# A change to a kernel

A Trainium2 kernel in raw Bass. Each change is traced through the code before it is run; then its result is given, and at the end why.

## The inputs

From the reference program:

~~~python
kernel_name = 'mk_vit_tower_postln_d2_tok_img768_r4_a0de96'
~~~

The reference program's inputs, by name, type and shape:

~~~text
x: float32 [64, 3, 96, 96]
L0_tok_ln_weight: float32 [3840]
L0_tok_ln_bias: float32 [3840]
L0_tok_proj_weight: float32 [192, 3840]
L0_tok_proj_bias: float32 [192]
L0_attn_dw_w: float32 [192, 1, 9]
L0_attn_pw_w: float32 [12, 16, 16]
L0_attn_pw_b: float32 [192]
L0_attn_ak_w: float32 [12, 9, 16]
L0_attn_ak_b: float32 [108]
L0_attn_pt_w: float32 [192, 192]
L0_attn_pt_b: float32 [192]
L0_ffn_gate_w: float32 [8, 192]
L0_ffn_w1: float32 [8, 512, 192]
L0_ffn_w2: float32 [8, 192, 512]
L0_ffn_w3: float32 [8, 512, 192]
L0_ffn_ws1: float32 [512, 192]
L0_ffn_ws2: float32 [192, 512]
L0_ffn_ws3: float32 [512, 192]
L1_attn_w_qkv: float32 [2304, 192]
L1_attn_w_out: float32 [192, 768]
L1_attn_b_out: float32 [192]
L1_attn_scale: float32 [12]
L1_ffn_ln_gamma: float32 [192]
L1_ffn_ln_beta: float32 [192]
L1_ffn_router_w: float32 [192, 8]
L1_ffn_w1: float32 [8, 192, 768]
L1_ffn_w2: float32 [8, 768, 192]
~~~

## The kernel

This version passes the check below. Parts that the changes do not touch are left out, as marked.

~~~python
import numpy as np
from contextlib import ExitStack
import concourse.bass as bass
from concourse import mybir
F32 = mybir.dt.float32
F16 = mybir.dt.float16
BF16 = mybir.dt.bfloat16
I32 = mybir.dt.int32
ALU = mybir.AluOpType
ACT = mybir.ActivationFunctionType
AX = mybir.AxisListType.X
P = 128
B, C, IMG, PATCH = 64, 3, 96, 16
GRID = IMG // PATCH
L = GRID * GRID
T = B * L
NT = T // P
D = 192
DB = D - P
WS = 256.0
SHIFTS = 5
PD = PATCH * PATCH * SHIFTS * C
CLASSES = ((5, 294), (5, 294), (4, 168), (3, 12), (1, 192))
KR = sum(n for _, n in CLASSES)
KC, NK = 120, KR // 120
EPS = 1e-5
# ... lines 27 to 32 left out
E = 8
# ... lines 34 to 36 left out
NM = INNER // P
PAIR = 2 * L
# ... lines 39 to 42 left out
RING = 6
ROW = D + 2
AHEAD = 2
class Chain:
    def __init__(self, eng, sem):
        self.eng, self.sem, self.n = eng, sem, 0
    def link(self, ins):
        self.n += 1
        ins.then_inc(self.sem, 1)
        self.eng.wait_ge(self.sem, self.n)
def rows(ap, n):
    return ap.rearrange("(a n) -> a n", a=1).to_broadcast([n, ap.shape[0]])
def five(nc, out, xh, xl, ah, al, b):
    nc.tensor.matmul(out, xh[:, 0], ah, start=True, stop=False)
    nc.tensor.matmul(out, xl[:, 0], ah, start=False, stop=False)
    nc.tensor.matmul(out, xh[:, 0], al, start=False, stop=False)
    nc.tensor.matmul(out, xh[:, 1], b, start=False, stop=False)
    return nc.tensor.matmul(out, xl[0:DB, 1], b[0:DB], start=False, stop=True)
# ... lines 61 to 75 left out
def pairs(eng, n, step):
    with eng.Fori(0, n // 2) as i:
        for u in range(2):
            step(2 * i + u, u, i)
# ... lines 80 to 94 left out
def scope(nc, ctx, tag):
    sb = lambda n, s, d=F32: ctx.enter_context(nc.sbuf_tensor(tag + n, s, d))
    ps = lambda n, s, d=F32: ctx.enter_context(nc.psum_tensor(tag + n, s, d))
    def sem(n):
        SPENT.append(nc.alloc_semaphore(tag + n))
        return SPENT[-1]
    return sb, ps, sem
def patch_projection(nc, dr, h, ident):
    ctx = ExitStack()
    with ctx:
        sb, pst, sem = scope(nc, ctx, "pp_")
        x = [sb(f"x{u}", [P, KR]) for u in range(2)]
        xh, xl = sb("xh", [KC, 2, NK, P], F16), sb("xl", [KC, 2, NK, P], F16)
# ... lines 108 to 117 left out
        st = sb("st", [P, NT, len(CLASSES) * 6])
        mv = sb("mv", [P, NT, 2])
        rstd = sb("rstd", [P, NT])
# ... lines 121 to 125 left out
        link = sem("link")
        ones_set, wsum_done, sums_done, centred, w_hi, w_ready = (
            sem(n) for n in ("ones_set", "wsum_done", "sums_done", "centred", "w_hi", "w_ready"))
        x_transposed, x_counted, hi_done, lo_done, xs_free, mm_done, acc_free = (
            sem(n) for n in ("x_transposed", "x_counted", "hi_done", "lo_done", "xs_free", "mm_done", "acc_free"))
        var_done, std_done = sem("var_done"), sem("std_done")
        block = ctx.enter_context(nc.Block())
        @block.sync
        def _(sp):
            sp.dma_start(wl[:], dr["tok_w"]).then_inc(w_in, 16)
            for u in range(2):
                sp.dma_start(x[u][:], dr["x"][u]).then_inc(x_in[u], 16)
            def load(t, u, i):
                sp.wait_ge(x_transposed, t + 1)
                sp.wait_ge(x_counted, t + 1)
                sp.dma_start(x[u][:], dr["x"][t + 2]).then_inc(x_in[u], 16)
            pairs(sp, NT - 2, load)
        @block.gpsimd
        def _(pool):
            nc.gpsimd.memset(ones[:], 1.0).then_inc(ones_set, 1)
        @block.scalar
        def _(act):
            act.sem_inc(acc_free, AHEAD)
            for dst, name in ((lnw, "tok_lnw"), (lnb, "tok_lnb"), (negmult, "tok_negmult")):
                act.dma_start(dst[:], dr[name]).then_inc(small_in, 16)
            act.dma_start(pbias[:], dr["tok_b"].rearrange("(a n) -> a n", a=1)).then_inc(small_in, 16)
            act.dma_start(cw[:], rows(dr["tok_class"], P)).then_inc(small_in, 16)
            act.wait_ge(centred, 1)
            nc.scalar.activation(wh[:], wsum[:], ACT.Copy, scale=WS).then_inc(w_hi, 1)
            def split_hi(t, u, i):
                act.wait_ge(x_transposed, t + 1)
                act.wait_ge(mm_done, t + 1)
                nc.scalar.activation(xh[:, u], xt[u][:].rearrange("p (k q) -> p k q", k=NK), ACT.Copy).then_inc(hi_done, 1)
            def evacuate(t, u, i):
                act.wait_ge(mm_done, t + 1 + AHEAD)
                nc.scalar.activation(h[:, t, 0:D], acc[u][:, 0:D], ACT.Copy, scale=1.0 / WS).then_inc(acc_free, 1)
            skewed(act, NT, split_hi, evacuate)
            act.wait_ge(var_done, 1)
            nc.scalar.activation(rstd[:], rstd[:], ACT.Sqrt).then_inc(std_done, 1)
        @block.vector
        def _(dve):
            ch = Chain(dve, link)
            dve.sem_inc(lo_done, AHEAD)
# ... lines 169 to 179 left out
            nc.vector.engine_nop().then_inc(wsum_done, 1)
# ... lines 181 to 188 left out
            nc.vector.scalar_tensor_tensor(wlo[:], wsum[:], WS, wh[:], ALU.mult, ALU.subtract).then_inc(w_ready, 1)
            def count(t, u, i):
# ... lines 191 to 196 left out
                dve.wait_ge(hi_done, t + 1)
                dve.wait_ge(mm_done, t + 1)
                nc.vector.tensor_tensor(xl[:, u], xt[u][:].rearrange("p (k q) -> p k q", k=NK), xh[:, u],
                                        ALU.subtract).then_inc(lo_done, 1)
            pairs(dve, NT, count)
            dve.wait_ge(lo_done, NT + AHEAD)
# ... lines 203 to 206 left out
            nc.vector.tensor_scalar(rstd[:], mv[:, :, 1], EPS, None, ALU.add).then_inc(var_done, 1)
            dve.wait_ge(std_done, 1)
            dve.wait_ge(acc_free, NT + AHEAD)
            ch.link(nc.vector.reciprocal(rstd[:], rstd[:]))
            for t in range(NT):
                nc.vector.scalar_tensor_tensor(h[:, t, 0:D], h[:, t, 0:D], rstd[:, t:t + 1], bias[:], ALU.mult, ALU.add)
        @block.tensor
        def _(pe):
            pe.sem_inc(mm_done, AHEAD)
            pe.wait_ge(ones_set, 1)
            pe.wait_ge(wsum_done, 1)
            for k in range(NK):
                nc.tensor.matmul(ps[:, 0:D], ones[:], wsum[:, k, :], start=(k == 0), stop=(k == NK - 1))
            nc.tensor.matmul(ps2[:, 0:D], ones[:], bsum[:], start=True, stop=False)
            nc.tensor.matmul(ps2[:, 0:D], ones[0:1, :], pbias[:], start=False, stop=True).then_inc(sums_done, 1)
            pe.wait_ge(w_ready, 1)
            def transpose(t, u, i):
                pe.wait_ge(x_in[u], 16 * (i + 1))
                pe.wait_ge(lo_done, t + 1)
                for k in range(NK):
                    ins = nc.tensor.transpose(xt[u][:, k * P:(k + 1) * P], x[u][:, k * KC:(k + 1) * KC], ident[:])
                ins.then_inc(x_transposed, 1)
            def project(t, u, i):
                pe.wait_ge(lo_done, t + 1 + AHEAD)
                pe.wait_ge(acc_free, t + 1)
                for a, b in ((xh, wh), (xl, wh), (xh, wlo)):
                    for k in range(NK):
                        ins = nc.tensor.matmul(acc[u][:, 0:D], a[:, u, k, :], b[:, k, :],
# ... lines 235 to 305 stand in the diff
        sb, pst, sem = scope(nc, ctx, "dc_")
        xa, xb = sb("xa", [P, NTP, P]), sb("xb", [P, HTP, P])
        ca, cb = sb("ca", [P, NT, P]), sb("cb", [P, HT, P])
        csh, csl = sb("csh", [P, NT + HT, P], F16), sb("csl", [P, NT + HT, P], F16)
        wdw, wpb = sb("wdw", [P, 2, K]), sb("wpb", [P, 2])
        wst = sb("wst", [P, 2 * P + 2 * HA * K + 2 * D])
        wh, wl = (sb(n, [P, 2 * P + 2 * HA * K + 2 * D], F16) for n in ("wh", "wl"))
        akb, ptb = sb("akb", [P, H * K]), sb("ptb", [P, D])
# ... lines 314 to 317 left out
        pw = [pst(f"pw{u}", [P, 512]) for u in range(2)]
        pk = [pst(f"pk{u}", [P, 512]) for u in range(2)]
        pv = [pst(f"pv{u}", [P, 512]) for u in range(2)]
        w_in, bias_in, w_hi, w_ready, link, plink = (sem(n) for n in ("w_in", "bias_in", "w_hi", "w_ready", "link", "plink"))
        x_ready, edges, conv_done, pw_done, ca_done, c_hi, c_lo = (
            sem(n) for n in ("x_ready", "edges", "conv_done", "pw_done", "ca_done", "c_hi", "c_lo"))
        k_done, k_out, v_done, v_out, centred, exp_done, halo, prod_done, prod_used = (
            sem(n) for n in ("k_done", "k_out", "v_done", "v_out", "centred", "exp_done", "halo", "prod_done", "prod_used"))
# ... lines 326 to 328 left out
        block = ctx.enter_context(nc.Block())
        @block.sync
        def _(sp):
            sp.dma_start(wst[:], dr["dc_w"]).then_inc(w_in, 16)
            sp.dma_start(wdw[:], dr["dc_dw"]).then_inc(bias_in, 16)
            sp.dma_start(wpb[:], dr["dc_pwb"]).then_inc(bias_in, 16)
            sp.dma_start(akb[:], rows(dr["dc_akb"], P)).then_inc(bias_in, 16)
            sp.dma_start(ptb[:], rows(dr["dc_ptb"], P)).then_inc(bias_in, 16)
            sp.wait_ge(v_out, NT + AHEAD)
            sp.wait_ge(edges, 1)
            with nc.allow_non_contiguous_dma(reason="rows of other partitions"):
                sp.dma_start(v[1:P:2, 0:PAD, :], v[0:P:2, NT:NT + PAD, :]).then_inc(halo, 16)
                sp.dma_start(v[0:P:2, NT + PAD:NTP, :], v[1:P:2, PAD:2 * PAD, :]).then_inc(halo, 16)
        @block.gpsimd
        def _(pool):
# ... lines 344 to 357 left out
            nc.gpsimd.tensor_tensor(xb[DB:P, HT + PAD:HTP, even], xh[DB:P, 1, 0:PAD, odd], xl[DB:P, 1, 0:PAD, odd], ALU.add).then_inc(x_ready, 1)
            pool.wait_ge(x_ready, 1)
            for n, (g, t0) in enumerate(CH):
# ... lines 361 to 363 left out
                nc.gpsimd.tensor_tensor(csl[:, o:o + 3, :], c[:, t0:t0 + 3, :], csh[:, o:o + 3, :], ALU.subtract).then_inc(c_lo, 1)
            for k in range(K):
# ... lines 366 to 368 left out
                nc.gpsimd.tensor_tensor(h[:], h[:], prod[k % 2][:], ALU.add).then_inc(prod_used, 1)
        @block.scalar
        def _(act):
            act.sem_inc(v_out, AHEAD)
            act.wait_ge(w_in, 16)
            nc.scalar.activation(wh[:], wst[:], ACT.Copy, scale=WS).then_inc(w_hi, 1)
            for n, (g, t0) in enumerate(CH):
                act.wait_ge(ca_done, n + 1)
                c = (ca, cb)[g]
                o = NT * g + t0
                nc.scalar.activation(csh[:, o:o + 3, :], c[:, t0:t0 + 3, :], ACT.Copy).then_inc(c_hi, 1)
            act.wait_ge(centred, 1)
            nc.scalar.activation(kern[:], kern[:], ACT.Exp).then_inc(exp_done, 1)
        @block.vector
        def _(dve):
# ... lines 384 to 418 left out
            for k in range(K):
                if k >= 2:
                    dve.wait_ge(prod_used, k - 1)
                nc.vector.tensor_tensor(prod[k % 2][:].rearrange("p t (h d) -> p (t h) d", d=IPG),
                                        v[:, k:k + NT, :].rearrange("p t (h d) -> p (t h) d", d=IPG),
                                        k3[:, :, k:k + 1].to_broadcast([P, NT * H, IPG]), ALU.mult).then_inc(prod_done, 1)
        @block.tensor
        def _(pe):
# ... lines 427 to 451 left out
def experts(nc, dr, x, h, xh, xl, idents, slots, sums, tag, hid, gated, shared):
# ... lines 453 to 462 left out
    with ctx:
        sb, pst, sem = scope(nc, ctx, tag)
        w = sb("w", [P, ne, COLS], F16)
        wst = [sb(f"wst{u}", [P, 2 * nw + n2]) for u in range(2)]
        rst, rh, rl = sb("rst", [P, 2, E]), sb("rh", [P, 2, E], F16), sb("rl", [P, 2, E], F16)
        lg, pr, sel1, sel2, tmp = (sb(n, [P, NT, E]) for n in ("lg", "pr", "sel1", "sel2", "tmp"))
        both = sb("both", [P, E, NT], F16)
        rank, tot, incl, ones = (sb(n, [P, E, NT]) for n in ("rank", "tot", "incl", "ones"))
        consts = sb("consts", [P, E + NT + NB])
        cnt, nblk, iblk, start = (sb(n, [P, E]) for n in ("cnt", "nblk", "iblk", "start"))
        m, m1, m2, rd = (sb(n, [P, NT]) for n in ("m", "m1", "m2", "rd"))
        pos = sb("pos", [P, 2, NT], I32)
        ebt, ebf, eb = sb("ebt", [1, NB, E]), sb("ebf", [1, NB]), sb("eb", [1, NB], I32)
# ... lines 476 to 478 left out
        xb = [sb(f"xb{u}", [P, ROW + DB]) for u in range(R)]
        xsh, xsl = sb("xsh", [P, 2, 2, P], F16), sb("xsl", [P, 2, 2, P], F16)
        act_out = [sb(f"act{u}", [P, hid]) for u in range(2)] if gated else None
        g = [sb(f"g{u}", [P, hid]) for u in range(2)]
        gh, gl = sb("gh", [P, 2, nm, P], F16), sb("gl", [P, 2, nm, P], F16)
        ys = [sb(f"ys{u}", [P, D]) for u in range(R)]
        ph = [[pst(f"ph{u}{k}", [P, 512]) for k in range(2)] for u in range(2)]
        px = pst("px", [P, 512])
        pt = pst("pt", [P, nm * P])
        py = pst("py", [P, 512])
        w_in = [sem(f"w_in{u}") for u in range(2)]
        (w_split, w_hi, r_in, r_hi, r_ready, l_done, l_out, link, centred, exp_done, both_done, rank_done, consts_in) = (
            sem(n) for n in ("w_split", "w_hi", "r_in", "r_hi", "r_ready", "l_done", "l_out", "link", "centred", "exp_done",
                             "both_done", "rank_done", "consts_in"))
        fill_set, filled, rows_copied, rows_marked, routed, scattered, sums_in, y_seen = (
            sem(n) for n in ("fill_set", "filled", "rows_copied", "rows_marked", "routed", "scattered", "sums_in", "y_seen"))
        h_done, g_done, t_done, y_done = (sem(n) for n in ("h_done", "g_done", "t_done", "y_done"))
        xl_done, gl_done, y_out = (sem(n) for n in ("xl_done", "gl_done", "y_out"))
        xt_done, xh_done, silu_done, gh_done = (sem(n) for n in ("xt_done", "xh_done", "silu_done", "gh_done"))
        x_in, y_sent = ([sem(f"{n}{u}") for u in range(R)] for n in ("x_in", "y_sent"))
        block = ctx.enter_context(nc.Block())
        @block.sync
        def _(sp):
            sp.dma_start(consts[:], rows(dr["consts"], P)).then_inc(consts_in, 16)
            sp.dma_start(rst[:], dr[tag + "router"]).then_inc(r_in, 16)
            sp.wait_ge(fill_set, 2)
            for u in range(R):
                sp.dma_start(slots.rearrange("(b p) c -> p b c", p=P)[:, u:NB:R, :],
                             fill[:, u:u + 1, :].to_broadcast([P, len(range(u, NB, R)), ROW])).then_inc(filled, 16)
            for e in range(ne):
# ... lines 509 to 511 left out
                sp.dma_start(wst[e % 2][:], dr[tag + "w"][e_]).then_inc(w_in[e % 2], 16)
            sp.wait_ge(scattered, 16 * 2 * NT)
            def load(n, u, q):
                at = bass.ds(n * P, P)
                sp.dma_start(xb[u][:, 0:D], slots[at, 0:D]).then_inc(x_in[u], 16)
                sp.dma_start(xb[u][:, D:D + ROW - P], slots[at, P:ROW]).then_inc(x_in[u], 16)
            for n in range(R):
                load(n, n, 0)
            def reload(n, u, q):
                sp.wait_ge(y_sent[u], 16 * (q + 1))
                load(n + R, u, q + 1)
# ... lines 523 to 529 stand in the diff
            nc.gpsimd.iota(fill[:, :, ROW - 1:ROW].bitcast(I32), pattern=[[P, R]], base=2 * T, channel_multiplier=1).then_inc(fill_set, 1)
            nc.gpsimd.memset(ones[:], 1.0)
            for a in range(2):
                nc.gpsimd.iota(xr[:, a, :, ROW - 1:ROW].bitcast(I32), pattern=[[2, NT]], base=a, channel_multiplier=2 * NT)
            nc.gpsimd.tensor_copy(xr[:, 1, :, 0:D], x[:]).then_inc(rows_marked, 1)
            pool.wait_ge(rows_copied, 1)
            pool.wait_ge(rows_marked, 1)
            pool.wait_ge(filled, 16 * R)
            pool.wait_ge(routed, 1)
            for t in range(NT):
                for a in range(2):
                    nc.gpsimd.indirect_dma_start(out=slots, out_offset=bass.IndirectOffsetOnAxis(ap=pos[:, a, t:t + 1], axis=0),
                                                 in_=xr[:, a, t, :], in_offset=None).then_inc(scattered, 16)
            def send(n, u, q):
                pool.wait_ge(y_out, NS + n + 2)
                pool.sem_inc(y_seen, 1)
                nc.gpsimd.indirect_dma_start(out=sums, out_offset=bass.IndirectOffsetOnAxis(ap=xb[u][:, ROW + DB - 1:ROW + DB].bitcast(I32), axis=0),
                                             in_=ys[u][:], in_offset=None).then_inc(y_sent[u], 16)
            pipelined(pool, NB, R, (0, send))
        @block.scalar
        def _(act):
            act.wait_ge(r_in, 16)
            nc.scalar.activation(rh[:], rst[:], ACT.Copy, scale=WS).then_inc(r_hi, 1)
            act.wait_ge(centred, 1)
            nc.scalar.activation(pr[:], lg[:], ACT.Exp).then_inc(exp_done, 1)
            nc.scalar.activation(xr[:, 0, :, 0:D], x[:], ACT.Copy).then_inc(rows_copied, 1)
            def split_weights(v, i):
# ... lines 557 to 559 left out
                nc.scalar.activation(w[:, e_, O_2H:O_2L], wst[v][:, 2 * nw:], ACT.Copy, scale=WS).then_inc(w_hi, 1)
# ... lines 561 to 567 left out
            def rows_hi(n, u, q):
                act.wait_ge(xt_done, n + 1)
                act.wait_ge(h_done, NS + n + 1)
                nc.scalar.activation(xsh[:, u % 2], px[:, 0:2 * P].rearrange("p (c q) -> p c q", c=2), ACT.Copy).then_inc(xh_done, 1)
            def silu_of(base):
                def silu(n, u, q):
                    v = u % 2
                    act.wait_ge(h_done, base + n + 1 + AHEAD)
                    if gated:
                        act.wait_ge(g_done, base + n + 1)
                        nc.scalar.activation(act_out[v][:], ph[v][0][:, 0:hid], ACT.Silu, scale=1.0 / WS).then_inc(silu_done, 1)
                    else:
                        act.wait_ge(t_done, base + n + 1)
                        nc.scalar.activation(g[v][:, 0:wcol], ph[v][0][:, 0:wcol], ACT.Silu, scale=1.0 / WS)
                        nc.scalar.activation(g[v][:, wcol:], ph[v][1][:, 0:wcol], ACT.Silu, scale=1.0 / WS).then_inc(g_done, 1)
                return silu
            def hidden_hi_of(base):
                def hidden_hi(n, u, q):
                    act.wait_ge(t_done, base + n + 1 + AHEAD)
                    act.wait_ge(y_done, base + n + 1)
                    nc.scalar.activation(gh[:, u % 2], pt[:].rearrange("p (m q) -> p m q", m=nm), ACT.Copy).then_inc(gh_done, 1)
                return hidden_hi
            if shared:
                pipelined(act, NS, 4, (2, silu_of(0)), (1, hidden_hi_of(0)), (0, more_weights))
            pipelined(act, NB, R, (3, rows_hi), (2, silu_of(NS)), (1, hidden_hi_of(NS)))
        @block.vector
# ... lines 594 to 600 stand in the diff
                ch.link(nc.vector.tensor_scalar(h[:], h[:], 2.0, None, ALU.mult))
# ... lines 602 to 610 stand in the diff
                st = wst[v]
                nc.vector.scalar_tensor_tensor(w[:, e_, O_AL:O_2H], st[:, 0:nw], WS, w[:, e_, 0:nw], ALU.mult, ALU.subtract)
                nc.vector.scalar_tensor_tensor(w[DB:P, e_, O_B:O_AL], st[DB:P, nw:2 * nw], WS, w[DB:P, e_, O_B:O_AL], ALU.mult, ALU.subtract)
                nc.vector.scalar_tensor_tensor(w[:, e_, O_2L:COLS], st[:, 2 * nw:], WS, w[:, e_, O_2H:O_2L], ALU.mult, ALU.subtract).then_inc(w_split, 1)
# ... lines 615 to 622 stand in the diff
            ch.link(TR(m[:], lg[:], AX, ALU.max))
            TT(lg[:], lg[:], over(m[:], E), ALU.subtract).then_inc(centred, 1)
            dve.wait_ge(exp_done, 1)
            ch.link(TR(m[:], pr[:], AX, ALU.add))
            ch.link(nc.vector.reciprocal(m[:], m[:]))
            ch.link(TT(pr[:], pr[:], over(m[:], E), ALU.mult))
            dve.wait_ge(consts_in, 16)
            order, blocks_of, block_no = consts[:, 0:E], consts[:, E:E + NT], consts[:, E + NT:]
            for mk, sel in ((m1, sel1), (m2, sel2)):
                ch.link(TR(mk[:], pr[:], AX, ALU.max))
                ch.link(TT(sel[:], pr[:], over(mk[:], E), ALU.is_ge))
                ch.link(TT(sel[:], sel[:], each(order, NT), ALU.mult))
                ch.link(TR(m[:], sel[:], AX, ALU.max))
                ch.link(TT(sel[:], sel[:], over(m[:], E), ALU.is_equal))
                if mk is m1:
                    ch.link(nc.vector.scalar_tensor_tensor(pr[:], sel[:], -2.0, pr[:], ALU.mult, ALU.add))
            TT(both[:].rearrange("p e t -> p t e"), sel1[:], sel2[:], ALU.add).then_inc(both_done, 1)
            ch.link(TT(rd[:], m1[:], m2[:], ALU.add))
            if shared:
                ch.link(nc.vector.tensor_scalar(rd[:], rd[:], 1e-20, None, ALU.add))
            ch.link(nc.vector.reciprocal(rd[:], rd[:]))
            dve.wait_ge(rows_marked, 1)
# ... lines 645 to 666 left out
            nc.vector.tensor_copy(eb[:], ebf[:]).then_inc(routed, 1)
            dve.wait_ge(rows_copied, 1)
# ... lines 669 to 672 left out
            def rows_lo(n, u, q):
                dve.wait_ge(xh_done, n + 1)
                dve.wait_ge(h_done, NS + n + 1)
                TT(xsl[:, u % 2], px[:, 0:2 * P].rearrange("p (c q) -> p c q", c=2), xsh[:, u % 2], ALU.subtract).then_inc(xl_done, 1)
            def gate_of(base):
                def gate(n, u, q):
                    v = u % 2
                    if gated:
                        dve.wait_ge(silu_done, base + n + 1)
                        dve.wait_ge(t_done, base + n + 1)
                        nc.vector.scalar_tensor_tensor(g[v][:], ph[v][1][:, 0:hid], 1.0 / WS, act_out[v][:], ALU.mult, ALU.mult).then_inc(g_done, 1)
                return gate
            def hidden_lo_of(base):
                def hidden_lo(n, u, q):
                    dve.wait_ge(gh_done, base + n + 1)
                    TT(gl[:, u % 2], pt[:].rearrange("p (m q) -> p m q", m=nm), gh[:, u % 2], ALU.subtract).then_inc(gl_done, 1)
                return hidden_lo
            def add_shared(n, u, q):
                dve.wait_ge(y_done, n + 1 + AHEAD)
                nc.vector.scalar_tensor_tensor(h[:, n, :], py[:, 0:D], 1.0 / WS, h[:, n, :], ALU.mult, ALU.add).then_inc(y_out, 1)
            def share(n, u, q):
                dve.wait_ge(y_done, NS + n + 1 + AHEAD)
                nc.vector.tensor_scalar(ys[u][:], py[:, 0:D], xb[u][:, ROW + DB - 2:ROW + DB - 1], None, ALU.mult).then_inc(y_out, 1)
# ... lines 696 to 713 stand in the diff
            nc.tensor.matmul(ph[0][1][:, 0:E * NT], ones16[:], cols, start=True, stop=True).then_inc(rank_done, 1)
            pe.wait_ge(routed, 1)
            sorted_rows = lambda n, v: (xsh[:, v], xsl[:, v])
            def first_of(base, parts, expert):
                def first(n, u, q):
                    v = u % 2
                    e = expert(n)
                    if parts is sorted_rows:
                        pe.wait_ge(xl_done, n + 2)
                    pe.wait_ge(g_done, base + n + 1)
                    for k in range(2):
                        c = k * wcol
                        ins = five(nc, ph[v][k][:, 0:wcol], *parts(n, v), w[:, e, c:c + wcol],
                                   w[:, e, O_AL + c:O_AL + c + wcol], w[:, e, O_B + c:O_B + c + wcol])
                    ins.then_inc(h_done, 1)
# ... lines 729 to 741 left out
            def turn_of(base):
                def turn(n, u, q):
                    v = u % 2
                    pe.wait_ge(g_done, base + n + 1 + AHEAD)
# ... lines 746 to 748 left out
                    ins.then_inc(t_done, 1)
# ... lines 750 to 762 left out
def attention_weights(nc, dr, h, w, small):
# ... lines 764 to 766 left out
    with ctx:
        sb, pst, sem = scope(nc, ctx, "aw_")
        wst, wost = sb("wst", [P, 2, 3 * INNER]), sb("wost", [P, NM * D])
        bout, mst = sb("bout", [P, D]), sb("mst", [2, (1 + H1 // 2) * PAIR])
        w_in, small_in, w_hi, isc_inv = (sem(n) for n in ("w_in", "small_in", "w_hi", "isc_inv"))
        block = ctx.enter_context(nc.Block())
        @block.sync
        def _(sp):
            sp.dma_start(bout[:], rows(dr["at_bout"], P)).then_inc(small_in, 16)
            sp.dma_start(mst[:], dr["at_mask"]).then_inc(small_in, 16)
            sp.dma_start(isc[:], dr["at_scale"]).then_inc(small_in, 16)
            sp.dma_start(fold[:], dr["at_fold"]).then_inc(small_in, 16)
            sp.dma_start(wst[:], dr["at_wqkv"]).then_inc(w_in, 16)
            sp.dma_start(wost[:], dr["at_wout"]).then_inc(w_in, 16)
        @block.scalar
        def _(act):
            act.wait_ge(w_in, 32)
            nc.scalar.activation(wqh[:], wst[:, 0], ACT.Copy, scale=WS)
            nc.scalar.activation(wqb[:], wst[:, 1], ACT.Copy, scale=WS)
            nc.scalar.activation(woh[:], wost[:], ACT.Copy, scale=WS).then_inc(w_hi, 1)
        @block.vector
        def _(dve):
            dve.wait_ge(small_in, 64)
            nc.vector.tensor_copy(mask[:], mst[:])
            nc.vector.reciprocal(isc[:], isc[:]).then_inc(isc_inv, 1)
            dve.wait_ge(isc_inv, 1)
            nc.vector.tensor_scalar(isc[:], isc[:], 1.0 / WS, None, ALU.mult)
            dve.wait_ge(w_hi, 1)
            nc.vector.scalar_tensor_tensor(wql[:], wst[:, 0], WS, wqh[:], ALU.mult, ALU.subtract)
            nc.vector.scalar_tensor_tensor(wqb[DB:P], wst[DB:P, 1], WS, wqb[DB:P], ALU.mult, ALU.subtract)
            nc.vector.scalar_tensor_tensor(wol[:], wost[:], WS, woh[:], ALU.mult, ALU.subtract)
        @block.gpsimd
        def _(pool):
            pool.wait_ge(small_in, 64)
            nc.gpsimd.tensor_tensor(h[:], h[:], bout[:].rearrange("p (a n) -> p a n", a=1).to_broadcast([P, NT, D]), ALU.add)
def attention(nc, dr, h, xh, xl, ident):
    ctx = ExitStack()
    with ctx:
        sb, pst, sem = scope(nc, ctx, "at_")
# ... lines 806 to 824 left out
        ph, pl = sb("ph", [PAIR, 2, 2, W6], F16), sb("pl", [PAIR, 2, 2, W6], F16)
# ... lines 826 to 833 left out
        qk_lo, s_done, t_done, o_done = (sem(n) for n in ("qk_lo", "s_done", "t_done", "o_done"))
# ... lines 835 to 838 left out
        block = ctx.enter_context(nc.Block())
# ... lines 840 to 848 left out
        def _(pe):
# ... lines 850 to 913 left out
        def _(act):
            act.sem_inc(pq_out, 1)
            def ahead(place):
                def step(n, u, q):
# ... lines 918 to 921 left out
                    if k < 2 * NM:
                        act.wait_ge(sq_used, g * 2 * NM + k + 1)
                        to = ss[v][:, k // NM, :] if k % NM == 0 else sq[k % NM - 1][:]
# ... lines 925 to 958 left out
        def _(dve):
# ... lines 960 to 992 left out
            def values_lo(n, u, q):
                dve.wait_ge(v_hi, n + 1)
                two = lambda a: a.rearrange("p (a n) -> p a n", a=2)
                nc.vector.scalar_tensor_tensor(two(vl[:, u % 2]), pv[0:PAIR, :, 0:HALF], 1.0 / WS, two(vh[:, u % 2]), ALU.mult, ALU.subtract).then_inc(v_lo, 1)
            def sums(n, u, q):
                v = u % 2
                dve.wait_ge(exp_done, n + 1)
                nc.vector.tensor_reduce(rs[v][:], heads(sm[v][:]), AX, ALU.add).then_inc(rs_done, 1)
                dve.wait_ge(rs_done, n + 1)
                nc.vector.reciprocal(rs[v][:], rs[v][:]).then_inc(rs_inv, 1)
            def turned_lo(n, u, q):
                dve.wait_ge(t_hi, n + 1)
                nc.vector.tensor_tensor(pl[:, u % 2], pt[0:PAIR, :, 0:W6], ph[:, u % 2], ALU.subtract).then_inc(t_lo, 1)
            def mixed_lo(n, u, q):
                dve.wait_ge(o_hi, n + 1)
                at = bass.ds(n * 4, 4)
                nc.vector.tensor_tensor(ol[:, :, :, at], po[:, 0:W6].rearrange("p (m t q) -> p m t q", m=NM, q=4), oh[:, :, :, at], ALU.subtract).then_inc(o_lo, 1)
            pipelined(dve, PAIRS, 2 * GP, (3, others_of_group(scale)), (2, centre), (6, roots), (3, first_of_group(scale)), (1, values_lo), (2, sums), (1, turned_lo), (0, mixed_lo))
            def project(t, u, i):
                dve.wait_ge(p_done, t + 1)
                nc.vector.scalar_tensor_tensor(h[:, t, :], pv[:, u, 0:D], 1.0 / WS, h[:, t, :], ALU.mult, ALU.add).then_inc(p_out, 1)
            pairs(dve, NT, project)
        @block.gpsimd
        def _(pool):
            pool.sem_inc(sq_used, NM)
            for two in (qk_lo, s_done, t_done, o_done):
                pool.sem_inc(two, AHEAD)
            def ahead(n, u, q):
                g, v = 2 * q + u // GP, u // GP
                for k in range(5 * (u % GP), min(5 * (u % GP) + 5, 2 * NM)):
                    pool.wait_ge(sq_done, g * 2 * NM + k + 1)
                    pool.wait_ge(sq_used, g * 2 * NM + k + NM)
                    if k % NM == 0:
                        pool.sem_inc(sq_used, 1)
                    else:
                        to = ss[v][:, k // NM, :]
                        nc.gpsimd.tensor_tensor(to, to, sq[k % NM - 1][:], ALU.add).then_inc(sq_used, 1)
            def scaled_lo(n, u, q):
                pool.wait_ge(qk_hi, n + 1)
                nc.gpsimd.tensor_tensor(qsl[:, u % 2], qs[u % 2][:], qsh[:, u % 2], ALU.subtract).then_inc(qk_lo, 1)
            def probabilities(n, u, q):
                pool.wait_ge(rs_inv, n + 1)
                nc.gpsimd.tensor_tensor(heads(sm[u % 2][:]), heads(sm[u % 2][:]), over(rs[u % 2]), ALU.mult).then_inc(prob_done, 1)
            pipelined(pool, PAIRS, 2 * GP, (3, others_of_group(scaled_lo)), (2, probabilities), (3, first_of_group(scaled_lo)), (7, ahead))
def constants(nc, ident, ident16, tri, ones16):
    with nc.semaphore("const_set") as const_set, nc.Block() as block:
        @block.gpsimd
        def _(pool):
            nc.gpsimd.memset(ident[:], 0.0).then_inc(const_set, 1)
            nc.gpsimd.memset(ident16[:], 0.0).then_inc(const_set, 1)
            nc.gpsimd.memset(ones16[:], 1.0).then_inc(const_set, 1)
            pool.wait_ge(const_set, 3)
            for m in (ident, ident16):
                nc.gpsimd.affine_select(out=m[:], in_=m[:], compare_op=ALU.not_equal, fill=1.0, base=0,
                                        pattern=[[-1, P]], channel_multiplier=1)
            nc.gpsimd.affine_select(out=tri[:], in_=ones16[:], compare_op=ALU.is_gt, fill=0.0, base=0,
                                    pattern=[[1, P]], channel_multiplier=-1)
# ... lines 1050 to 1053 left out
def build(nc, dr, out, stage):
    SPENT.clear()
    with (nc.sbuf_tensor("h", [P, NT, D], F32) as h, nc.sbuf_tensor("ident", [P, P], F32) as ident,
          nc.sbuf_tensor("ident16", [P, P], F16) as ident16, ExitStack() as stack):
        tri = stack.enter_context(nc.sbuf_tensor("tri", [P, P], F16))
        ones16 = stack.enter_context(nc.sbuf_tensor("ones16", [P, P], F16))
        constants(nc, ident, ident16, tri, ones16)
        slots = nc.dram_tensor("slots", [NB * P, ROW], F32, kind="Internal").ap()
        sums = nc.dram_tensor("sums", [2 * T + RING * P, D], F32, kind="Internal").ap()
        xh = stack.enter_context(nc.sbuf_tensor("xh", [P, 2, NT, P], F16))
# ... lines 1064 to 1090 stand in the diff
        for y in range(-1, PATCH + 1):
            for x in range(-1, PATCH + 1):
                if not (0 <= y < PATCH or 0 <= x < PATCH):
                    continue
                fs = []
                for s, (dy, dx) in enumerate(((0, 0), (0, 1), (0, -1), (1, 0), (-1, 0))):
                    py, px = y + dy, x + dx
                    inside = 0 <= py < PATCH and 0 <= px < PATCH
                    fs.append((py * PATCH + px) * SHIFTS * C + s * C + c if inside else PD)
                pix.append((sum(f < PD for f in fs), c, y, x, fs))
    pix.sort(key=lambda p: -p[0])
    return [p[1:4] for p in pix], np.array([p[4] for p in pix]).T, np.array([p[0] for p in pix])
def lay_out(inp):
# ... lines 1104 to 1108 left out
    for r, (c, y, x) in enumerate(pix):
# ... lines 1110 to 1159 left out
def kernel(**inputs):
# ... lines 1161 to 1164 left out
    dr = {k: nc.dram_tensor("in_" + k, v.shape, mybir.dt.from_np(v.dtype), kind="ExternalInput").ap() for k, v in d.items()}
# ... lines 1166 to 1169 left out
~~~

## The check

Each version is built for the chip and then run in the instruction-level simulator with its race detector on. The run must end, and the outputs must be finite and agree with the reference within bounds. A version can fail by a data race, a semaphore race, a deadlock, NaN or inf, wrong values, a read of memory that it has not written, or a refusal by the build. The simulator fills memory that was never written with NaN and refuses most reads of bytes that still belong to an earlier tile.

## Change 1, to the kernel above

~~~diff
--- before.py
+++ after.py
@@ -235,71 +235,107 @@
                                                start=(a is xh and b is wh and k == 0), stop=(b is wlo and k == NK - 1))
                 ins.then_inc(mm_done, 1)
             skewed(pe, NT, transpose, project)
-def normalise(nc, z, h, xh, xl, ident16, tag, affine=None):
+def normalise(nc, z, h, tag, split=None, affine=None, out=None):
     ctx = ExitStack()
     with ctx:
         sb, pst, sem = scope(nc, ctx, tag)
+        parts, n = range(3), NT // 3
+        part = lambda c: slice(c * n, (c + 1) * n)
         st, mv, rstd = sb("st", [P, NT, 6]), sb("mv", [P, NT, 2]), sb("rstd", [P, NT])
-        sh, sl = sb("sh", [P, NT, 2 * P], F16), sb("sl", [P, NT, 2 * P], F16)
         gb = sb("gb", [P, 2, D])
-        ts = [pst(f"ts{u}", [P, 4, P], F16) for u in range(2)]
-        link, var_done, std_done, h_done, hi_done, lo_done, t_done, t_used, gb_in = (
-            sem(n) for n in ("link", "var_done", "std_done", "h_done", "hi_done", "lo_done", "t_done", "t_used", "gb_in"))
-        halves = ((slice(0, P), slice(0, P)), (slice(P, P + DB), slice(P, D)), (slice(P + DB, 2 * P), slice(P, D)))
+        stats_done, var_done, std_done, inv_done, link, h_done, gb_in, out_done = (
+            sem(n) for n in ("stats_done", "var_done", "std_done", "inv_done", "link", "h_done", "gb_in", "out_done"))
+        if split is not None:
+            xh, xl, ident16 = split
+            sh, sl = sb("sh", [P, NT, 2 * P], F16), sb("sl", [P, NT, 2 * P], F16)
+            ts = [pst(f"ts{u}", [P, 2, 4, P], F16) for u in range(n // 2)]
+            hi_done, lo_done, t_done, xh_used, xl_used = (sem(n) for n in ("hi_done", "lo_done", "t_done", "xh_used", "xl_used"))
+            halves = ((slice(0, P), slice(0, P)), (slice(P, P + DB), slice(P, D)), (slice(P + DB, 2 * P), slice(P, D)))
         block = ctx.enter_context(nc.Block())
+        @block.sync
+        def _(sp):
+            if affine is not None:
+                for j in range(2):
+                    sp.dma_start(gb[:, j, :], rows(affine[j], P)).then_inc(gb_in, 16)
+            if out is not None:
+                for c in parts:
+                    sp.wait_ge(h_done, c + 1)
+                    sp.dma_start(out[:, part(c), :], h[:, part(c), :]).then_inc(out_done, 16)
+                sp.wait_ge(out_done, 16 * len(parts))
         @block.vector
         def _(dve):
             ch = Chain(dve, link)
             if z is not None:
-                for t in range(NT):
-                    ins = nc.vector.bn_stats(st[:, t, :], z[:, t, :])
-                ch.link(ins)
-                for t in range(NT):
-                    ins = nc.vector.bn_aggr(mv[:, t, :], st[:, t, :])
-                ch.link(ins)
-                nc.vector.tensor_scalar(rstd[:], mv[:, :, 1], EPS, None, ALU.add).then_inc(var_done, 1)
-                dve.wait_ge(std_done, 1)
-                ch.link(nc.vector.reciprocal(rstd[:], rstd[:]))
-                for t in range(NT):
-                    ins = nc.vector.tensor_scalar(h[:, t, :], z[:, t, :], mv[:, t, 0:1], rstd[:, t:t + 1], ALU.subtract, ALU.mult)
-                ch.link(ins)
-                if affine is not None:
-                    dve.wait_ge(gb_in, 32)
-                    for j, op in ((0, ALU.mult), (1, ALU.add)):
-                        ch.link(nc.vector.tensor_tensor(h[:], h[:], gb[:, j:j + 1, :].to_broadcast([P, NT, D]), op))
-            nc.vector.engine_nop().then_inc(h_done, 1)
-            dve.wait_ge(hi_done, 1)
-            for n, (a, b) in enumerate(halves):
-                ins = nc.vector.tensor_tensor(sl[:, :, a], h[:, :, b], sh[:, :, a], ALU.subtract)
-            ins.then_inc(lo_done, 1)
+                for c in parts:
+                    for t in range(NT)[part(c)]:
+                        ins = nc.vector.bn_stats(st[:, t, :], z[:, t, :])
+                    ins.then_inc(stats_done, 1)
+                    dve.wait_ge(stats_done, c + 1)
+                    for t in range(NT)[part(c)]:
+                        ins = nc.vector.bn_aggr(mv[:, t, :], st[:, t, :])
+                    ch.link(ins)
+                    nc.vector.tensor_scalar(rstd[:, part(c)], mv[:, part(c), 1], EPS, None, ALU.add).then_inc(var_done, 1)
+                for c in parts:
+                    dve.wait_ge(std_done, c + 1)
+                    nc.vector.reciprocal(rstd[:, part(c)], rstd[:, part(c)]).then_inc(inv_done, 1)
+                    dve.wait_ge(inv_done, c + 1)
+                    for t in range(NT)[part(c)]:
+                        ins = nc.vector.tensor_scalar(h[:, t, :], z[:, t, :], mv[:, t, 0:1], rstd[:, t:t + 1], ALU.subtract, ALU.mult)
+                    if affine is not None:
+                        ch.link(ins)
+                        dve.wait_ge(gb_in, 32)
+                        for j, op in ((0, ALU.mult), (1, ALU.add)):
+                            ins = nc.vector.tensor_tensor(h[:, part(c), :], h[:, part(c), :], gb[:, j:j + 1, :].to_broadcast([P, n, D]), op)
+                            if j == 0:
+                                ch.link(ins)
+                    ins.then_inc(h_done, 1)
+            if split is not None:
+                for k in range(NT // 2):
+                    dve.wait_ge(t_done, k + 1)
+                    nc.vector.tensor_copy(xl[:, :, 2 * k:2 * k + 2, :], ts[k % (n // 2)][:, :, 2:4, :].rearrange("p t c q -> p c t q")).then_inc(xl_used, 1)
         @block.scalar
         def _(act):
-            if affine is not None:
-                for j in range(2):
-                    act.dma_start(gb[:, j, :], rows(affine[j], P)).then_inc(gb_in, 16)
             if z is not None:
-                act.wait_ge(var_done, 1)
-                nc.scalar.activation(rstd[:], rstd[:], ACT.Sqrt).then_inc(std_done, 1)
-            act.wait_ge(h_done, 1)
-            for n, (a, b) in enumerate(halves):
-                ins = nc.scalar.activation(sh[:, :, a], h[:, :, b], ACT.Copy)
-            ins.then_inc(hi_done, 1)
-            def unload(t, u, i):
-                act.wait_ge(t_done, t + 1)
-                nc.scalar.activation(xh[:, :, t, :], ts[u][:, 0:2, :], ACT.Copy)
-                nc.scalar.activation(xl[:, :, t, :], ts[u][:, 2:4, :], ACT.Copy).then_inc(t_used, 1)
-            act.sem_inc(t_used, AHEAD)
-            pairs(act, NT, unload)
+                for c in parts:
+                    act.wait_ge(var_done, c + 1)
+                    nc.scalar.activation(rstd[:, part(c)], rstd[:, part(c)], ACT.Sqrt).then_inc(std_done, 1)
+            def split_hi(c):
+                if z is not None:
+                    act.wait_ge(h_done, c + 1)
+                for a, b in halves:
+                    ins = nc.scalar.activation(sh[:, part(c), a], h[:, part(c), b], ACT.Copy)
+                ins.then_inc(hi_done, 1)
+            def unload(c):
+                for k in range(NT // 2)[c * n // 2:(c + 1) * n // 2]:
+                    act.wait_ge(t_done, k + 1)
+                    nc.scalar.activation(xh[:, :, 2 * k:2 * k + 2, :], ts[k % (n // 2)][:, :, 0:2, :].rearrange("p t c q -> p c t q"), ACT.Copy).then_inc(xh_used, 1)
+            if split is not None:
+                split_hi(0)
+                split_hi(1)
+                unload(0)
+                split_hi(2)
+                unload(1)
+                unload(2)
+        @block.gpsimd
+        def _(pool):
+            if split is not None:
+                for c in parts:
+                    pool.wait_ge(hi_done, c + 1)
+                    for a, b in halves:
+                        ins = nc.gpsimd.tensor_tensor(sl[:, part(c), a], h[:, part(c), b], sh[:, part(c), a], ALU.subtract)
+                    ins.then_inc(lo_done, 1)
         @block.tensor
         def _(pe):
-            pe.wait_ge(hi_done, 1)
-            pe.wait_ge(lo_done, 1)
-            def transpose(t, u, i):
-                pe.wait_ge(t_used, t + 1)
-                for n, s in enumerate((sh, sh, sl, sl)):
-                    ins = nc.tensor.transpose(ts[u][:, n, :], s[:, t, (n % 2) * P:(n % 2 + 1) * P], ident16[:])
-                ins.then_inc(t_done, 1)
-            pairs(pe, NT, transpose)
+            if split is not None:
+                for k in range(NT // 2):
+                    pe.wait_ge(lo_done, 2 * k // n + 1)
+                    if k >= n // 2:
+                        pe.wait_ge(xh_used, k - n // 2 + 1)
+                        pe.wait_ge(xl_used, k - n // 2 + 1)
+                    for i in range(2):
+                        for m, s in enumerate((sh, sh, sl, sl)):
+                            ins = nc.tensor.transpose(ts[k % (n // 2)][:, i, m, :], s[:, 2 * k + i, (m % 2) * P:(m % 2 + 1) * P], ident16[:])
+                    ins.then_inc(t_done, 1)
 def dynamic_convolution(nc, dr, h, xh, xl):
     ctx = ExitStack()
     with ctx:
@@ -523,7 +559,9 @@
             pipelined(sp, NB - R, R, (0, reload))
             for u in range(R):
                 sp.wait_ge(y_sent[u], 16 * len(range(u, NB, R)))
-            sp.dma_start(z, sums[0:2 * T, :].rearrange("(p t a) c -> p t a c", t=NT, a=2)).then_inc(sums_in, 16)
+            for c in range(3):
+                part = slice(c * NT // 3, (c + 1) * NT // 3)
+                sp.dma_start(z[:, part], sums[0:2 * T, :].rearrange("(p t a) c -> p t a c", t=NT, a=2)[:, part]).then_inc(sums_in, 16)
         @block.gpsimd
         def _(pool):
             nc.gpsimd.memset(fill[:, :, 0:ROW - 1], 0.0).then_inc(fill_set, 1)
@@ -594,7 +632,6 @@
         def _(dve):
             ch = Chain(dve, link)
             dve.sem_inc(g_done, AHEAD)
-            dve.sem_inc(l_out, AHEAD)
             for one in (y_out, gl_done, xl_done):
                 dve.sem_inc(one, 1)
             if not shared:
@@ -602,9 +639,6 @@
             dve.wait_ge(r_hi, 1)
             ch.link(nc.vector.scalar_tensor_tensor(rl[:], rst[:], WS, rh[:], ALU.mult, ALU.subtract))
             nc.vector.tensor_copy(rh[DB:P, 1, :], rl[DB:P, 1, :]).then_inc(r_ready, 1)
-            def logits(t, u, i):
-                dve.wait_ge(l_done, t + 1)
-                nc.vector.tensor_scalar(lg[:, t, :], ph[u][0][:, 0:E], 1.0 / WS, None, ALU.mult).then_inc(l_out, 1)
             def split_weights(v, i):
                 e_ = E * shared if type(i) is int and v + 2 * i == 0 else v + 2 * i - shared
                 dve.wait_ge(w_hi, v + 2 * i + 1)
@@ -615,8 +649,9 @@
             def more_weights(n, u, q):
                 if u % 2 and not (type(q) is int and q > 0):
                     split_weights(*((1, q) if u == 1 else (0, q + 1)))
-            pairs(dve, NT, logits)
-            dve.wait_ge(l_out, NT + AHEAD)
+            dve.wait_ge(l_done, NT)
+            nc.vector.tensor_scalar(lg[:].rearrange("p t e -> p (t e)"), ph[0][0][:, 0:NT * E], 1.0 / WS, None, ALU.mult).then_inc(l_out, 1)
+            dve.wait_ge(l_out, 1)
             over = lambda a, n: a.rearrange("p (n a) -> p n a", a=1).to_broadcast([a.shape[0], a.shape[1], n])
             each = lambda a, n: a.rearrange("p (a n) -> p a n", a=1).to_broadcast([a.shape[0], n, a.shape[1]])
             TT, TR = nc.vector.tensor_tensor, nc.vector.tensor_reduce
@@ -696,18 +731,18 @@
             if shared:
                 pipelined(dve, NS, 4, (2, gate_of(0)), (1, hidden_lo_of(0)), (0, add_shared), (0, more_weights))
             pipelined(dve, NB, R, (3, rows_lo), (2, gate_of(NS)), (1, hidden_lo_of(NS)), (0, share))
-            dve.wait_ge(sums_in, 16)
-            for a in range(2):
-                ch.link(TT(h[:], h[:], z[:, :, a, :], ALU.add))
+            for c in range(3):
+                dve.wait_ge(sums_in, 16 * (c + 1))
+                part = slice(c * NT // 3, (c + 1) * NT // 3)
+                for a in range(2):
+                    ch.link(TT(h[:, part, :], h[:, part, :], z[:, part, a, :], ALU.add))
         @block.tensor
         def _(pe):
             for two in (h_done, t_done, y_done):
                 pe.sem_inc(two, AHEAD)
             pe.wait_ge(r_ready, 1)
-            def logits(t, u, i):
-                pe.wait_ge(l_out, t + 1)
-                five(nc, ph[u][0][:, 0:E], xh[:, :, t, :], xl[:, :, t, :], rh[:, 0, :], rl[:, 0, :], rh[:, 1, :]).then_inc(l_done, 1)
-            pairs(pe, NT, logits)
+            with pe.Fori(0, NT) as t:
+                five(nc, ph[0][0][:, bass.ds(t * E, E)], xh[:, :, t, :], xl[:, :, t, :], rh[:, 0, :], rl[:, 0, :], rh[:, 1, :]).then_inc(l_done, 1)
             pe.wait_ge(both_done, 1)
             cols = both[:].rearrange("p e t -> p (e t)")
             nc.tensor.matmul(ph[0][0][:, 0:E * NT], tri[:], cols, start=True, stop=True)
@@ -1064,27 +1099,22 @@
         xl = stack.enter_context(nc.sbuf_tensor("xl", [P, 2, NT, P], F16))
         patch_projection(nc, dr, h, ident)
         if stage >= 1:
-            normalise(nc, None, h, xh, xl, ident16, "n0_")
+            normalise(nc, None, h, "n0_", (xh, xl, ident16))
             dynamic_convolution(nc, dr, h, xh, xl)
-            normalise(nc, h, h, xh, xl, ident16, "n1_")
+            normalise(nc, h, h, "n1_", (xh, xl, ident16), out=out if stage == 1 else None)
         if stage >= 2:
             experts(nc, dr, h, h, xh, xl, (ident, tri, ones16), slots, sums, "f0_", HID0, True, 1)
-            normalise(nc, h, h, xh, xl, ident16, "n2_")
+            normalise(nc, h, h, "n2_", (xh, xl, ident16), out=out if stage == 2 else None)
         if stage >= 3:
             recycle_semaphores(nc)
             attention(nc, dr, h, xh, xl, ident)
             h2 = stack.enter_context(nc.sbuf_tensor("h2", [P, NT, D], F32))
-            normalise(nc, h, h, xh, xl, ident16, "n3_")
+            normalise(nc, h, h, "n3_", out=out if stage == 3 else None)
         if stage >= 4:
             recycle_semaphores(nc)
-            normalise(nc, h, h2, xh, xl, ident16, "n4_", affine=(dr["f1_gamma"], dr["f1_beta"]))
+            normalise(nc, h, h2, "n4_", (xh, xl, ident16), affine=(dr["f1_gamma"], dr["f1_beta"]))
             experts(nc, dr, h2, h, xh, xl, (ident, tri, ones16), slots, sums, "f1_", HID1, False, 0)
-            normalise(nc, h, h, xh, xl, ident16, "n5_")
-        with nc.semaphore("out_done") as out_done, nc.Block() as block:
-            @block.sync
-            def _(sp):
-                sp.dma_start(out, h[:]).then_inc(out_done, 16)
-                sp.wait_ge(out_done, 16)
+            normalise(nc, h, h, "n5_", out=out)
 def pixel_rows():
     pix = []
     for c in range(C):
~~~

### Trace

1. The diff, hunk by hunk.
- `normalise`: new signature with `split`, `affine` and `out`. Work is cut into three parts of n = 6 tiles. `ts` becomes three tiles `[P, 2, 4, P]` F16. The low half moves to GpSimd and the `xl` unload to VectorE. Semaphores: `stats_done, var_done, std_done, inv_done, link, h_done, gb_in, out_done, hi_done, lo_done, t_done, xh_used, xl_used`.
- `experts` sync: one load of `z` becomes three, all on `sums_in`.
- `experts` vector: the `l_out` seed is removed, and logits are read from `ph[0][0]` in one instruction.
- `experts` vector tail: waits `16 * (c + 1)` on `sums_in`, with adds per part.
- `experts` tensor: a `Fori` writes 18 groups into one bank of `ph[0][0]`.
- `build`: new calls; the output DMA moves into `normalise`.

2. Sizes. T = 64·36 = 2304, so NT = 18 and n = 6. A `ts` tile is 2·4·128·2 = 2048 bytes, exactly one bank, and `n // 2` = 3 of them take three of eight banks. `sh` and `sl` keep their size, so SBUF does not grow in `normalise`.

3. Statistics on VectorE. For c = 0, `bn_stats` of tiles 0 to 5 ends with `stats_done` 1 and a wait. `bn_aggr` is linked, then `var_done` 1 follows. ScalarE waits `var_done, c + 1`, takes the root of its six columns and raises `std_done`. VectorE waits `std_done, c + 1`, inverts, and waits `inv_done, c + 1` before using `rstd`. The parts are disjoint, with c = 2 ending at column 17. Each of these semaphores has one engine raising it in queue order. No read of a stale `rstd` remains.

4. The affine case. `ch.link(ins)` waits for the normalised tiles, `gb_in` is waited at 32 (both DMAs in full), the multiply is linked, and the add carries `h_done`. Without affine, the last `tensor_scalar` carries it. Both arms raise `h_done` once per part.

5. Can the new split pipeline deadlock? ScalarE runs `split_hi(0)`, `split_hi(1)`, `unload(0)`, `split_hi(2)`, `unload(1)`, `unload(2)`. `unload(0)` needs `t_done` 1 to 3. TensorE trips k = 0, 1, 2 wait only for `lo_done` 1, which needs `hi_done` 1. Trip 3 waits `lo_done` 2, `xh_used` 1 and `xl_used` 1. VectorE finishes all of `h` before its copies, so `split_hi(2)` gets `h_done` 3. Trip 8 waits `lo_done` 3 and both used counts at 6, giving `t_done` 9. Every wait is reached.

6. Is `sh` visible to TensorE, which waits only `lo_done`? GpSimd waits `hi_done, c + 1` before the subtraction that raises `lo_done`, so the order passes through it. GpSimd touches only `sl`, `h` and `sh`, all in SBUF, which is legal.

7. Two engines read one bank in `unload`. After `t_done, k + 1`, ScalarE reads columns `0:2` and VectorE columns `2:4` of the same `ts[k % (n // 2)]`, and nothing orders the two. The Trainium skill's PSUM page says that ScalarE and VectorE reading one bank and quadrant at once raise a collision, reads included. For k = 0 in `n0_`, ScalarE may still be in `split_hi(1)` while VectorE copies; an overlap is possible but depends on timing. Neither access writes, so no bytes change under a reader in program terms. Whether the check treats a read against a read as a conflict is not shown. This stays an open risk for B.

8. Slot reuse in `ts`. At k = 3 both used counts must be 1, so the write to `ts[0]` follows both reads. The destinations `xh` and `xl` cover tiles 2k and 2k+1, up to 17. Patterns have partition plus three dims, and the F16 read of PSUM is legal.

9. Logits. The `Fori` writes columns 8t to 8t + 7 of `ph[0][0]`, up to column 143, inside 512. Each group opens with `start=True`, which clears bits over the whole bank but leaves data. The groups run one after the other, so no open sum is cut. VectorE waits `l_done` 18 and reads `0:NT * E`, then waits `l_out` 1. The removed TensorE wait on `l_out` protected alternating banks; now the next printed TensorE write to this bank waits for `both_done`, which follows that read. Nothing is lost.

10. The load of `z`. SyncE runs, with no wait between trips, `sp.dma_start(z[:, part], ...).then_inc(sums_in, 16)` for parts 0:6, 6:12 and 12:18. All three can be in flight at once. VectorE then waits 16, 32 and 48. Does 16 mean that part 0 has landed? The Trainium skill's DMA page says that a DMA posts separate increments from its engines as each finishes, that completion is not FIFO per issuing engine, and that two DMAs in flight on one semaphore let a wait for the first be filled by the second.

11. With numbers: part 0 spreads over 16 engines, each adding 1. If 15 have finished and one engine has already finished part 1, `sums_in` is 16 and the first wait passes. `TT(h[:, part, :], h[:, part, :], z[:, part, a, :], ALU.add)` then reads tiles 0 to 5 while some partitions are missing. The wait at 32 has the same weakness against part 2. Only 48 is sound. The old line had one DMA and one wait at 16. Elsewhere the printed code uses one semaphore per buffer in flight (`x_in[u]`, `y_sent[u]`, `w_in[u]`) or waits for the whole sum, as `filled` at `16 * R`. No other line orders these loads.

12. Other DMA counts. `out_done` takes three DMAs but is waited only at 48, and each is issued after `h_done, c + 1`. `h` is not written again for that part. `gb_in` is waited at its total. These are sound.

13. `build`. `n3_` passes no `split`, so its unused names are never read and `xh`, `xl` are refilled by `n4_`. `n5_` writes `out` in three parts covering 0 to 17. Semaphores per `normalise` rise from 9 to 13, with `recycle_semaphores` before stages 3 and 4; the printed counts stay below the 256 on the core, of which some are reserved.

14. Weighing. The partial waits on `sums_in` can be met by increments of different DMAs on any schedule, by structure rather than by timing. The shared bank in `unload` is met earlier in the program but is read against read. The forecast is a semaphore race on `sums_in` at the tail of the first `experts` call, with a bank conflict in `n0_` as the alternative.

Verdict before the run: it fails with a semaphore race (chance of passing: 23 in 100).

### Result

The version failed with a data race.

~~~text
PsumBankConflict: PSUM bank conflict (core 0): Activation READ(n0_ts0) and the earlier DVE READ(n0_ts0) both use PSUM bank 0, partitions 0-31, and nothing orders them: the earlier instruction is DVE instruction #242 and engine Activation is only synchronized with DVE instructions through #241.
Prior Instruction I-666 : DVE TensorCopy wait:S[n0_t_done]>=1 out=[dt.float16@xl_set:[[4608, 128], [2304, 2], [1, 256]]] in=[dt.float16@n0_ts0_set+256:[[1024, 128], [128, 2], [512, 2], [1, 128]]]  update:S[n0_xl_used]++1
Current Instruction I-692 : ACT Activation wait:S[n0_t_done]>=1 out=[dt.float16@xh_set:[[4608, 128], [2304, 2], [1, 256]]] in=[dt.float16@n0_ts0_set:[[1024, 128], [128, 2], [512, 2], [1, 128]], 0, 1, 0] func=ActivationFunctionType.Copy  update:S[n0_xh_used]++1
~~~

## Trying a fix

Step 7 found this: VectorE's I-666 and ScalarE's I-692 read `n0_ts0`, bank 0, each after only `n0_t_done` 1, so ScalarE knows VectorE through #241, not #242. VectorE must wait for `xh_used`. Steps 10 and 11's `sums_in` counts are mended too, by one semaphore per load.

~~~diff
--- before.py
+++ after.py
@@ -292,5 +292,5 @@
             if split is not None:
                 for k in range(NT // 2):
-                    dve.wait_ge(t_done, k + 1)
+                    dve.wait_ge(xh_used, k + 1)
                     nc.vector.tensor_copy(xl[:, :, 2 * k:2 * k + 2, :], ts[k % (n // 2)][:, :, 2:4, :].rearrange("p t c q -> p c t q")).then_inc(xl_used, 1)
         @block.scalar
@@ -527,6 +527,7 @@
             sem(n) for n in ("w_split", "w_hi", "r_in", "r_hi", "r_ready", "l_done", "l_out", "link", "centred", "exp_done",
                              "both_done", "rank_done", "consts_in"))
-        fill_set, filled, rows_copied, rows_marked, routed, scattered, sums_in, y_seen = (
-            sem(n) for n in ("fill_set", "filled", "rows_copied", "rows_marked", "routed", "scattered", "sums_in", "y_seen"))
+        fill_set, filled, rows_copied, rows_marked, routed, scattered, y_seen = (
+            sem(n) for n in ("fill_set", "filled", "rows_copied", "rows_marked", "routed", "scattered", "y_seen"))
+        sums_in = [sem(f"sums_in{c}") for c in range(3)]
         h_done, g_done, t_done, y_done = (sem(n) for n in ("h_done", "g_done", "t_done", "y_done"))
         xl_done, gl_done, y_out = (sem(n) for n in ("xl_done", "gl_done", "y_out"))
@@ -562,5 +563,5 @@
             for c in range(3):
                 part = slice(c * NT // 3, (c + 1) * NT // 3)
-                sp.dma_start(z[:, part], sums[0:2 * T, :].rearrange("(p t a) c -> p t a c", t=NT, a=2)[:, part]).then_inc(sums_in, 16)
+                sp.dma_start(z[:, part], sums[0:2 * T, :].rearrange("(p t a) c -> p t a c", t=NT, a=2)[:, part]).then_inc(sums_in[c], 16)
         @block.gpsimd
         def _(pool):
@@ -733,5 +734,5 @@
             pipelined(dve, NB, R, (3, rows_lo), (2, gate_of(NS)), (1, hidden_lo_of(NS)), (0, share))
             for c in range(3):
-                dve.wait_ge(sums_in, 16 * (c + 1))
+                dve.wait_ge(sums_in[c], 16)
                 part = slice(c * NT // 3, (c + 1) * NT // 3)
                 for a in range(2):
~~~

`xh_used` k + 1 follows ScalarE's read of the same bank, which itself waited for `t_done`, so the copy follows the transposes too. ScalarE never waits for `xl_used`, so no circle of waits arises. Each `sums_in[c]` counts one DMA, at the cost of two more semaphores per `experts` call. The logits sharing one bank and any left-out use of `sums_in` remain the risks; both look small. Chance of passing: 83 in 100.

The patched version passed the check.

The run confirms that ordering VectorE's copy behind ScalarE's read cures the conflict, though the patched version was not run on a chip. It gives up the overlap of the two copies of one `k`; the `sums_in` hunk was not tested alone. "VectorE must wait" is too strong: the reverse order or separate banks would do. "ScalarE never waits for `xl_used`" holds only directly: from k = 3 its `t_done` wait depends on earlier `xl_used` counts, without a circle.

## Why change 1 failed

The Trainium skill's PSUM page gives the deciding rule: two engines that access one bank and quadrant at the same time collide, reads against reads and disjoint columns included. Before the change ScalarE unloaded both halves alone, so one engine's queue kept them apart. On a chip, by that page, overlapping reads raise `PSUM_COLLISION` and mostly return wrong data. Whether they overlap in time there was not run.

The trace in hindsight. Step 7 found the right pair, then closed it as an open risk: "Whether the check treats a read against a read as a conflict is not shown." It had just cited the PSUM page that includes reads. It also leaned on timing, though missing order was enough.

Step 14 then ranked a later place first. `n0_` runs before the first `experts` call, so bank 0 is met before `sums_in`. Its phrase "on any schedule" is false too: step 11's early pass needs one engine ahead and another behind. Step 13's rise from 9 to 13 semaphores holds only for calls with `split`; `n3_` and `n5_` create 8.

The `sums_in` hazard of steps 10 and 11 stands on the DMA page, but the failing run stopped earlier, so no run showed it. The patched version does not have it: each of three semaphores counts one load.

To carry over. When any two of TensorE, ScalarE and VectorE access PSUM, check that their accesses lie in different banks (or quadrants) or that waits order them, directly or through another engine; disjoint columns and read-only access do not suffice. Rank such a fault by its place in the program.
